# A change to a kernel

A Trainium2 kernel in raw Bass. Each change is traced through the code before it is run; then its result is given, and at the end why.

## The inputs

From the reference program:

~~~python
kernel_name = 'mk_vit_tower_d2_tok_img1024_r4_d17c4e'
~~~

The reference program's inputs, by name, type and shape:

~~~text
x: float32 [16, 3, 96, 96]
L0_tok_W: float32 [256, 768]
L0_tok_b: float32 [256]
L0_tok_cls_token: float32 [1, 1, 256]
L0_tok_pos_embed: float32 [1, 37, 256]
L0_attn_W_kv: float32 [256, 64]
L0_attn_g_kv: float32 [64]
L0_attn_W_kdec: float32 [64, 256]
L0_attn_W_vdec: float32 [64, 256]
L0_attn_W_q: float32 [256, 128]
L0_attn_W_qdec: float32 [128, 256]
L0_attn_W_krope: float32 [256, 512]
L0_attn_W_qrope: float32 [128, 512]
L0_attn_W_o: float32 [256, 256]
L0_ffn_shared_up: float32 [1, 256, 1024]
L0_ffn_shared_down: float32 [1, 1024, 256]
L0_ffn_routed_up: float32 [8, 256, 1024]
L0_ffn_routed_down: float32 [8, 1024, 256]
L0_ffn_router_w: float32 [256, 8]
L1_attn_w_in: float32 [256, 256]
L1_attn_w_x: float32 [256, 96]
L1_attn_w_dt: float32 [64, 256]
L1_attn_b_dt: float32 [256]
L1_attn_A_log: float32 [256, 16]
L1_attn_Dp: float32 [256]
L1_ffn_gate_weight: float32 [64, 256]
L1_ffn_e_bias: float32 [64]
L1_ffn_w1: float32 [64, 128, 256]
L1_ffn_w2: float32 [64, 256, 128]
L1_ffn_w3: float32 [64, 128, 256]
L1_ffn_shared_gate: float32 [256, 256]
L1_ffn_shared_up: float32 [256, 256]
L1_ffn_shared_down: float32 [256, 256]
~~~

## The kernel

This version passes the check below. Parts that the changes do not touch are left out, as marked.

~~~python
from contextlib import ExitStack
import numpy as np
import concourse.bass as bass
from concourse import mybir
F32 = mybir.dt.float32
BF16 = mybir.dt.bfloat16
ALU = mybir.AluOpType
ACT = mybir.ActivationFunctionType
AX = mybir.AxisListType
P = 128
B = 16
T = 37
NT = B * T
NTILE = -(-NT // P)
ROWS = [min(P, NT - P * t) for t in range(NTILE)]
NPAD = NTILE * P
HALF = NT // 2
# ... lines 18 to 26 left out
GROUPS = [(g * GR, min(GR, NT - g * GR)) for g in range(-(-NT // GR))]
# ... lines 28 to 30 left out
SCR_ROPE = 16 * NT + NG * NH * 32 + 2 * NT + 2 * NT + 4 * P
# ... lines 32 to 40 left out
ITEMS0 = (K0 * NT + (E0 - 1) * (TS - 1)) // TS
CHUNKS = -(-NT // TS)
# ... lines 43 to 53 left out
NDF, NDS, NS1 = 40, 40, 88
NLIST = NDF + NDS + NS1
MC = 128
LOOPS_MAX = 20
# ... lines 58 to 67 stand in the diff
ZEROED = 2
W1U = 2 * 2 * F1
W1C = W1U + D
REMOVED = -3e38
def vit_tower(nc, A, out):
    ctx = ExitStack()
    with ctx:
        def sb(name, shape, dt=F32):
            return ctx.enter_context(nc.sbuf_tensor(name, shape, dt))
# ... lines 77 to 92 left out
        before = sb("before", [P, 8, 8])
# ... lines 94 to 117 left out
        def views(*shapes):
            at, out_ = 0, []
            for rows, shape in shapes:
                n = int(np.prod(shape))
                v = scratch[0:rows, at:at + n]
# ... lines 123 to 127 left out
                at += n
            assert at <= SCR, at
# ... lines 130 to 133 left out
        patches = w0flat[:, 0:KP * NT].rearrange("p (k n) -> p k n", k=KP)
# ... lines 135 to 137 left out
        (qk, vpad, OT, kvn, qc, wkac, rt) = views(
            (P, (2, 4, 2, NT)), (GR, (NG, NH, 32)), (P, (2, NT)), (R_KV, (NT,)), (P, (NT,)), (R_KV, (4, P)),
            (P, (2, 4, NT)))
# ... lines 141 to 144 left out
        rt_c = w0dn[:, 0:2, :, :].rearrange("p s f d -> p (s f d)")[:, 0:4 * NT].rearrange("p (j n) -> p j n", j=4)
# ... lines 146 to 157 left out
        (hT0, xe, xeT, yT, ysb, yg, hTi) = views((P, (FT0, NT)), (HS, (SLOTS0, 2 * D)), (P, (SLOTS0, 2, TS)), (P, (2, TS)),
# ... lines 159 to 170 left out
        xrow = nc.dram_tensor("xrow", (NT, D), F32, kind="Internal").ap()
# ... lines 172 to 187 left out
        items = sb("items", [1, BEFORE_LAST + SLOTS0], mybir.dt.int32)
# ... lines 189 to 200 left out
        (u, dt, dtu, spa, spb, bT, cT, inpT, rest, barA, hs, hc, du, cb) = views(
            (P, (2, NT)), (P, (2, NT)), (P, (2, NT)), (P, (2, NT)), (P, (2, NT)),
            (NS, (NT,)), (NS, (NT,)), (NS, (NT,)), (96, (NT,)),
            (P, (BA, NT)), (P, (2, 2, NT)), (P, (RING, NT)), (P, (2, NT)), (P, (CROWS, NT)))
        rows_c = nc.dram_tensor("rows_c", (NS, NT), F32, kind="Internal").ap()
        inp3 = sb("inp3", [96, NT], BF16)
# ... lines 207 to 209 left out
        (silu_g, hT1, posm1, xe1, xeT1, ysp, hTs, sgs, acc_sb) = views(
            (P, (2, FIRST)), (P, (SLOTS1, NT)), (P, (NTILE, NR1 + 1)), (P, (2, 2, XGW)), (P, (2, 2 * MC)), (P, (2, D)),
            (P, (2, MC)), (P, (2, MC)), (P, (2, NTILE, D)))
        wsp = w0dn[:, :, :, :].rearrange("p s f d -> p (s f d)")[:, 0:GROUP * W1C].rearrange("p (q w) -> p q w", q=GROUP)
# ... lines 214 to 222 left out
        acc = [nc.dram_tensor(f"acc{q}", (XROWS, D), F32, kind="Internal").ap() for q in range(2)]
# ... lines 224 to 235 left out
        place = sb("place", [NR1, NS1])
        numbers = sb("numbers", [NR1, 3])
        kept = sb("kept", [NR1, 1])
        dense = sb("dense", [NR1, 2])
        active = sb("active", [NR1, 3])
        rank_n = sb("rank_n", [NR1, 3])
        onehot = sb("onehot", [NR1, NLIST])
# ... lines 243 to 249 stand in the diff
        attn2_in = sem("attn2_in")
        route_in = sem("route_in")
        scan_in = sem("scan_in")
# ... lines 253 to 280 left out
        yg_in = [[sem(f"yg_in{k}_{t}") for t in range(NTILE)] for k in range(K0)]
# ... lines 282 to 302 left out
        w1up_in = [sem(f"w1up_in{s}") for s in range(SLOTS1)]
        w1dn_in = [sem(f"w1dn_in{s}") for s in range(SLOTS1)]
        route1_mm, route1_step, lists_ready = sem("route1_mm"), sem("route1_step"), sem("lists_ready")
        gu_mm, silu_ready, hT_ready = sem("gu_mm"), sem("silu_ready"), sem("hT_ready")
        y1_mm, y1_taken, out_done = sem("y1_mm"), sem("y1_taken"), sem("out_done")
        items1_in, xg_in = sem("items1_in"), sem("xg_in")
        row_steps, oh_ready, l_mm, idx_ready = (sem(n) for n in ("row_steps", "oh_ready", "l_mm", "idx_ready"))
        xe1_in = [sem(f"xe1_in{q}") for q in range(2)]
        wsp_in = [sem(f"wsp_in{q}") for q in range(GROUP)]
        t_mm, xeT1_ready, su_mm, ssilu_ready = (sem(n) for n in ("t_mm", "xeT1_ready", "su_mm", "ssilu_ready"))
        hTs_ready, sy_mm, ysp_ready = (sem(n) for n in ("hTs_ready", "sy_mm", "ysp_ready"))
        acc_done = [sem(f"acc_done{q}") for q in range(2)]
        acc_in, acc_added = [sem(f"acc_in{q}") for q in range(2)], sem("acc_added")
# ... lines 316 to 318 left out
        def rows_landed(eng, n):
            eng.wait_ge(cb_in[n % 2 if n >= 2 else 0], 16 * (n // 2 + (n % 2 == 0)) if n >= 2 else 16)
        def low_product(eng, n):
            if n in BY_POOL:
                eng.wait_ge(hcg_ready, sum(k <= n for k in BY_POOL))
            else:
                eng.wait_ge(hc_ready, sum(k not in BY_POOL for k in range(n + 1)))
        def out_bank(x, grp):
            return 6 if grp == 2 and isinstance(x, int) and x < 2 else (4, 5, 4)[grp]
# ... lines 328 to 334 stand in the diff
                eng.wait_ge(xn_act, 2 * l + t - 1)
            else:
                eng.wait_ge(xn_ready, 3 * l + (3 if t == NTILE - 1 else t + 1))
        def normed_from(l, t):
            return h[:, t, :] if l < 3 else PS[:, t // 2, (t % 2) * D:(t % 2 + 1) * D]
        XT_BANK = (0, 2, 0, 3)
# ... lines 341 to 346 left out
        def _(sp):
# ... lines 348 to 379 left out
            for s in range(2):
                sp.dma_start(w1s[:, s, 0:W1U], A["w1"][NR1 + s, :, 0:W1U]).then_inc(w1up_in[s], 16)
                sp.dma_start(w1s[:, s, W1U:W1C], A["w1"][NR1 + s, :, W1U:W1C]).then_inc(w1dn_in[s], 16)
            for t in range(NTILE):
                xn_landed(sp, 1, t)
                sp.dma_start(xrow[t * P:t * P + ROWS[t], :], xn[0:ROWS[t], t, :]).then_inc(xg_in, 16)
            sp.wait_ge(items_ready, 1)
            for s in range(SLOTS0):
                e = sp.value_load(items[0:1, s:s + 1], min_val=1, max_val=E0 - 1)
# ... lines 389 to 391 left out
            iters0 = sp.value_load(items[0:1, ITERS_AT:ITERS_AT + 1], min_val=2, max_val=PAIRS0 + 1)
# ... lines 393 to 397 left out
            with sp.Fori(0, iters0 - 1) as i:
                for s in range(SLOTS0):
                    e = sp.value_load(items[0:1, bass.ds(i * SLOTS0 + (SLOTS0 + s), 1)], min_val=1, max_val=E0 - 1)
# ... lines 401 to 408 left out
            sp.dma_start(xg[NT:XROWS, :].rearrange("(p r) d -> p (r d)", r=2).rearrange("p (q w) -> p q w", w=2 * XGW // 4),
                         zeros[0:(XROWS - NT) // 2, 0:2 * XGW // 4].unsqueeze(1).broadcast_to(
                             [(XROWS - NT) // 2, 4, 2 * XGW // 4])).then_inc(xg_in, 16)
# ... lines 412 to 414 left out
            sp.dma_start(cb[:, 0:2, :], rows_c[0:2, :].unsqueeze(0).broadcast_to([P, 2, NT])).then_inc(cb_in[0], 16)
            for n in range(2, NS):
# ... lines 417 to 420 left out
                sp.dma_start(cb[:, n % CROWS, :], rows_c[n].unsqueeze(0).broadcast_to([P, NT])).then_inc(cb_in[n % 2], 16)
            for t in range(NTILE):
                xn_landed(sp, 3, t)
                sp.dma_start(xg[t * P:t * P + ROWS[t], 0:D], xn[0:ROWS[t], t, :]).then_inc(xg_in, 16)
            def load_up(d, x, s):
                e = sp.value_load(lists[0:1, d], min_val=0, max_val=NR1 - 1)
                sp.wait_ge(gu_mm, x * 2 - 2)
                sp.dma_start(w1s[:, s, 0:W1U], A["w1"][e, :, 0:W1U]).then_inc(w1up_in[s], 16)
                return e
            def load_down(e, x, s):
                sp.wait_ge(y1_mm, x * 3 - 3)
                sp.dma_start(w1s[:, s, W1U:W1C], A["w1"][e, :, W1U:W1C]).then_inc(w1dn_in[s], 16)
            def load_sparse(i, q):
                e = sp.value_load(lists[0:1, bass.ds(i * GROUP + (SE + q), 1)], min_val=0, max_val=NR1 - 1)
                sp.wait_ge(sy_mm, i * GROUP + (q + 1))
                sp.dma_start(wsp[:, q, :], A["w1"][e]).then_inc(wsp_in[q], 16)
            sp.wait_ge(route1_step, 3)
            first = [load_up(slice(FE + s, FE + s + 1), 2 + s, s) for s in range(SLOTS1)]
# ... lines 439 to 445 stand in the diff
            def load_experts(i, at, items):
                for s in range(SLOTS1):
                    x = i * 2 + (4 + s)
                    e = load_up(bass.ds(at(i, s), 1), x, s)
                    if items:
# ... lines 451 to 465 stand in the diff
        def rope_buffer(k):
            return rt_c if k % 3 == 2 else rt[:, k % 3]
        @block.gpsimd
        def _(pool):
            nc.gpsimd.memset(vpad[:, :, :, :], 0.0).then_inc(pool_zeroed, 1)
            nc.gpsimd.memset(zeros[:, :], 0.0).then_inc(pool_zeroed, 1)
            for k in range(7):
# ... lines 473 to 475 left out
                nc.gpsimd.tensor_tensor(qk[:, u % 2, m, 0, :], r[:, 0, :], r[:, 1, :], ALU.subtract)
# ... lines 477 to 485 left out
            for s in range(SLOTS0):
                pool.wait_ge(slots_ready, 2 + s)
                for j in range(2):
                    nc.gpsimd.indirect_dma_start(
                        xe[:, s, j * D:(j + 1) * D], None, xrow,
                        bass.IndirectOffsetOnAxis(ap=idx0[:, s, j:j + 1], axis=0)).then_inc(xe_in[s], 16)
# ... lines 492 to 494 left out
            for t in range(NTILE):
                for k in range(K0):
                    nc.gpsimd.indirect_dma_start(
                        rows_by_expert, bass.IndirectOffsetOnAxis(ap=slots[0:ROWS[t], k, t:t + 1], axis=0),
                        xn[0:ROWS[t], t, :], None).then_inc(sorted_out, 16)
            pool.wait_ge(items_ready, 2)
            iters0 = pool.value_load(items[0:1, ITERS_AT:ITERS_AT + 1], min_val=2, max_val=PAIRS0 + 1)
            pool.wait_ge(sorted_out, 16 * NTILE * K0)
            pool.wait_ge(tail_ready, 1)
            before_last = [pool.value_load(items[0:1, BEFORE_LAST + s:BEFORE_LAST + s + 1], min_val=0,
                                           max_val=PAIRS0) for s in range(SLOTS0)]
            with pool.Fori(0, iters0) as i:
# ... lines 507 to 512 left out
            def fetch(k):
                for t in range(NTILE):
                    nc.gpsimd.indirect_dma_start(
                        yg[0:ROWS[t], k, t, :], None, rows_by_expert,
                        bass.IndirectOffsetOnAxis(ap=slots[0:ROWS[t], k, t:t + 1], axis=0)).then_inc(yg_in[k][t], 16)
# ... lines 518 to 527 left out
            for q in range(2):
                for z in range(ZEROED):
                    pool.dma_start(acc[q][3 * P * z:3 * P * (z + 1), :].rearrange("(p r) d -> p r d", r=3),
                                   zeros[:, :].unsqueeze(1).broadcast_to([P, 3, D])).then_inc(acc_done[q], 16)
            pool.wait_ge(inp_part, 1)
            nc.gpsimd.tensor_tensor(rest[32:32 + NS, :], inpT, inp3[0:NS, :], ALU.subtract).then_inc(inp_rest, 1)
            pool.wait_ge(inp_part, 2)
            nc.gpsimd.tensor_tensor(rest[64:64 + NS, :], rest[32:32 + NS, :], inp3[32:32 + NS, :], ALU.subtract).then_inc(inp_rest, 1)
# ... lines 536 to 549 left out
            def passed():
                pool.sem_inc(pool_passed, 1)
                pool.wait_ge(pool_passed, 1)
            def gather_items(half):
                for q in range(2):
                    nc.gpsimd.indirect_dma_start(
# ... lines 556 to 566 stand in the diff
                    passed()
                    gather_items(1 - s)
                    for q in range(2):
                        pool.wait_ge(ysp_ready, hh * 2 + (2 + q + 1))
                        pool.wait_ge(acc_done[q], hh * 16 + 16 * ZEROED)
                        passed()
                        nc.gpsimd.indirect_dma_start(
# ... lines 574 to 585 stand in the diff
            def link(ins):
                steps[0] += 1
                ins.then_inc(act_step, 1)
                act.wait_ge(act_step, steps[0])
# ... lines 590 to 613 left out
            nc.scalar.activation(kvn, PS[0:R_KV, 4:6, :].rearrange("p b n -> p (b n)")[:, 0:NT], ACT.Copy,
# ... lines 615 to 688 left out
            iters0 = act.value_load(items[0:1, ITERS_AT:ITERS_AT + 1], min_val=2, max_val=PAIRS0 + 1)
            big = act.value_load(items[0:1, BIG_AT:BIG_AT + 1], min_val=1, max_val=PAIRS0)
# ... lines 691 to 696 left out
            with act.Fori(0, big) as i:
                gelus(i, TS)
            with act.Fori(big, iters0) as i:
# ... lines 700 to 739 left out
            for p, (a, b) in enumerate(ROUTER_PARTS):
                n, rows = ((2, P), (1, ROWS[4]))[p]
# ... lines 742 to 750 left out
            def silu_of(x, halves=(0, 1)):
                for n in halves:
                    c0, width = PARTS1[n]
                    silu_part(x, n, 2 * n, n + 1, c0, width).then_inc(silu_ready, 1)
            def silu_of_first(x, s):
                silu_part(x, s, 2 * s, 2, 0, FIRST).then_inc(silu_ready, 2)
            def keep_items(hh, q):
                act.wait_ge(t_mm, hh * 2 + (q + 1))
                nc.scalar.copy(xeT1[:, q, :], PS[:, 6 + q, 0:2 * MC]).then_inc(xeT1_ready, 1)
            act.sem_inc(ysp_ready, 2)
# ... lines 761 to 767 stand in the diff
                    nc.scalar.activation(sgs[:, q, :], PS[:, 6 + q, 2 * MC:3 * MC], ACT.Silu).then_inc(ssilu_ready, 1)
                for q in range(2):
                    act.wait_ge(sy_mm, hh * 2 + (GROUP + q + 1))
# ... lines 771 to 777 stand in the diff
                    keep_items(hh, 0)
# ... lines 779 to 794 stand in the diff
            def step(ins):
                steps[0] += 1
                ins.then_inc(dve_step, 1)
            def settle():
                dve.wait_ge(dve_step, steps[0])
            def link(ins):
                step(ins)
                settle()
            def layernorm(l, last_tile, first_of_last=None):
# ... lines 804 to 814 left out
                def normalize(t):
                    nc.vector.tensor_scalar(xn[:, t, :], normed_from(l, t), mv[:, t, 0:1], rstd[:, t:t + 1],
                                            ALU.subtract, ALU.mult).then_inc(xn_ready, 1)
# ... lines 818 to 854 left out
            for t in range(NTILE):
                step(nc.vector.tensor_tensor(h[0:ROWS[t], t, :], pos_rows[0:ROWS[t], t, :], cls_rows[0:ROWS[t], t, :], ALU.add))
            settle()
            def add_embedding(t):
                dve.wait_ge(embed_mm, t + 1)
                link(nc.vector.tensor_tensor(h[0:ROWS[t], t, :], PS[0:ROWS[t], t, 0:D], h[0:ROWS[t], t, :], ALU.add))
# ... lines 861 to 899 left out
            nc.vector.tensor_tensor(qk[:, 1, 3, 0, :], r[:, 0, :], r[:, 1, :], ALU.subtract)
# ... lines 901 to 973 left out
            nc.vector.tensor_tensor(lg0[:, :, :], logits, over_e(r5), ALU.subtract).then_inc(route0_step, 1)
# ... lines 975 to 1150 left out
            IB = [PS[:, 3 + 2 * q:5 + 2 * q, :].rearrange("p b n -> p (b n)")[:, 0:NT] for q in range(2)]
# ... lines 1152 to 1169 left out
            for x in (slice(0, 2 * P), slice(2 * P, NT)):
                nc.vector.tensor_tensor(hc[:, 3 + (NS - 1) % 3, x], hs[:, (NS - 1) % 2, 1, x], cb[:, (NS - 1) % CROWS, x],
                                        ALU.mult).then_inc(hc_ready, 1)
            def scanned_stats(t):
                dve.wait_ge(yscan_mm, t // 2 + 1)
                made = nc.vector.bn_stats(stats[0:ROWS[t], t, :], PS[0:ROWS[t], t // 2, (t % 2) * D:(t % 2 + 1) * D])
# ... lines 1176 to 1183 left out
            def hidden(x, slot, halves=(0, 1)):
                for n in halves:
                    c0, width = PARTS1[n]
                    dve.wait_ge(silu_ready, x * 2 + (n + 1))
                    nc.vector.tensor_tensor(hT1[:, slot, c0:c0 + width], silu_g[:, n, 0:width], PS[:, 2 * n + 1, 0:width],
                                            ALU.mult).then_inc(hT_ready, 1)
            def hidden_first(x, s):
                dve.wait_ge(silu_ready, x * 2 + 2)
                nc.vector.tensor_tensor(hT1[:, s, 0:FIRST], silu_g[:, s, 0:FIRST], PS[:, 2 * s + 1, 0:FIRST],
                                        ALU.mult).then_inc(hT_ready, 2)
            def add_output(x, gate, grps=(0, 1, 2), first=False):
                for grp in grps:
                    tiles = YG[grp]
                    dve.wait_ge(y1_mm, x * 3 + (grp + 1))
                    dve.wait_ge(y1_taken, x * 3 + (grp + 1))
                    for t in tiles:
                        y = PS[0:ROWS[t], out_bank(x, grp), (t % 2) * D:(t % 2 + 1) * D]
                        if gate is None:
                            last = nc.vector.tensor_tensor(h[0:ROWS[t], t, :], y, h[0:ROWS[t], t, :], ALU.add)
                        else:
                            last = nc.vector.scalar_tensor_tensor(h[0:ROWS[t], t, :], y, gate(t), h[0:ROWS[t], t, :],
                                                                  ALU.mult, ALU.add)
                    last.then_inc(y1_taken, 2 if first and grp == 1 else 1)
            dve.wait_ge(h_kept, 3)
            dve.sem_inc(y1_taken, 6)
            for p, (a, b) in enumerate(ROUTER_PARTS):
# ... lines 1210 to 1215 left out
            hidden(0, 0, (0,))
# ... lines 1217 to 1225 left out
            hidden(0, 0, (1,))
# ... lines 1227 to 1238 left out
            dve.wait_ge(route1_mm, 3)
            of_expert, of_early = PS[0:NR1, 7, N_AT:N_AT + 1], PS[0:NR1, 7, N_AT + 1:N_AT + 2]
            step(nc.vector.tensor_scalar(kept[:, :], of_expert, float(CAP), None, ALU.min))
# ... lines 1242 to 1256 stand in the diff
                    step(last)
                at += n
# ... lines 1259 to 1277 stand in the diff
            link(nc.vector.tensor_scalar(r5[:, :], r5[:, :], 1e-20, None, ALU.add))
            link(nc.vector.reciprocal(r5[:, :], r5[:, :]))
            link(nc.vector.tensor_scalar(r5[:, :], r5[:, :], SCALE1, None, ALU.mult))
# ... lines 1281 to 1285 left out
            nc.vector.scalar_tensor_tensor(gates1[:, :, 1:NR1 + 1], earlier, float(CAP), scores[:, :, :],
                                           ALU.is_lt, ALU.mult).then_inc(choice_ready, 1)
# ... lines 1288 to 1292 left out
            dve.wait_ge(lists_ready, 1)
            def gate_of(at):
                col = dve.value_load(lists[0:1, at], min_val=0, max_val=NR1 + 1)
                return lambda t: gates1[0:ROWS[t], t, :][:, bass.ds(col, 1)]
            def match_items(at, hh):
                for q in range(2):
                    col = dve.value_load(lists[0:1, at(q)], min_val=0, max_val=NR1)
                    if q == 0 and hh is not None:
                        dve.wait_ge(l_mm, hh + 1)
                    nc.vector.tensor_tensor(
                        oh[:, q, :, :], iota1[:, 0:MC].unsqueeze(1).broadcast_to([P, NTILE, MC]),
                        posm1[:, :, bass.ds(col, 1)].broadcast_to([P, NTILE, MC]), ALU.is_equal).then_inc(oh_ready, 1)
            def rows_of_items(n):
# ... lines 1306 to 1309 left out
                nc.vector.scalar_tensor_tensor(idx_nxt[:, :], got[:, :, 2], negslot[:, 0:1], found[:, :], ALU.mult,
                                               ALU.add).then_inc(idx_ready, 1)
            add_output(1, None)
            hidden(2, 0)
            dve.wait_ge(items1_in, 3 * 16)
            match_items(lambda q: slice(SCOL + q, SCOL + q + 1), None)
            it = gate_of(slice(FCOL, FCOL + 1))
            add_output(2, it, (0,))
            before_it, it = it, gate_of(slice(FCOL + 1, FCOL + 2))
            rows_of_items(1)
            hidden(3, 1, (0,))
# ... lines 1321 to 1327 stand in the diff
                hh = first_half(i, s)
                for q in range(2):
                    dve.wait_ge(acc_done[q], hh * 16 + 16 * (ZEROED - 1))
                dve.wait_ge(idx_ready, hh + 1)
                nc.vector.tensor_copy(idx_cur[:, s, :], idx_nxt[:, :]).then_inc(row_steps, 1)
                dve.wait_ge(row_steps, hh * 2 + 2)
                rows_of_items(hh + 2)
            def hidden_items(i, s):
                hh = first_half(i, s)
                for q in range(2):
                    col = dve.value_load(lists[0:1, bass.ds(i * GROUP + (SCOL + 2 * s + q), 1)], min_val=0, max_val=NR1)
# ... lines 1339 to 1383 stand in the diff
            def keep_busy(bank, n):
                for _ in range(n):
                    mm(PS[:, bank, :], zerosb[:, 0:P], zerosb[:, :], start=True, stop=True)
            def transpose_xn(l, tiles, fill=0):
                for t in tiles:
                    xn_landed(pe, l, t)
                    for c in range(2):
                        bank, at = (XT_BANK[l] + c, t) if t < NTILE - 1 else (XT_BANK[l] + 2, c)
                        last = nc.tensor.transpose(PS[:, bank, at * P:(at + 1) * P],
# ... lines 1393 to 1402 left out
            def embed(k, t):
                return mm(PS[0:ROWS[t], t, 0:D], patches[:, k, t * P:t * P + ROWS[t]], wtok[:, k, :], start=k == 0, stop=k == KP - 1)
# ... lines 1405 to 1665 left out
            for t in LATE:
                for f in range(FT0):
                    last = mm(PS[0:ROWS[t], t - LATE[0], 0:D], hT0[:, f, t * P:t * P + ROWS[t]], w0dn[:, SHARED, f, :],
# ... lines 1669 to 1709 left out
            def start_y():
                for bank in range(3):
                    mm(PS[:, bank, :], zerosb[:, 0:P], zerosb[:, :], start=True, stop=True, skip_group_check=True)
                for t in range(NTILE):
                    mm(PS[0:ROWS[t], t // 2, (t % 2) * D:(t % 2 + 1) * D], ident[0:ROWS[t], 0:ROWS[t]], h[0:ROWS[t], t, :],
                       start=False, stop=True, skip_group_check=True)
            def add_to_y(src, c, tiles=range(NTILE)):
                for t in tiles:
                    last = mm(PS[0:ROWS[t], t // 2, (t % 2) * D + c * P:(t % 2) * D + (c + 1) * P],
                              src[:, t * P:t * P + ROWS[t]], ident[:, :], start=False, stop=True, skip_group_check=True)
                return last
            def broadcast(bank, row, n, done, row_of=sel):
                mm(PS[:, bank, 0:512], row_of[:, n, :], row[:, 0:512], start=True, stop=True)
                mm(PS[:, bank + 1, 0:NT - 512], row_of[:, n, :], row[:, 512:NT], start=True, stop=True).then_inc(done, 1)
# ... lines 1724 to 1749 left out
            for p, (a, b) in enumerate(ROUTER_PARTS):
# ... lines 1751 to 1759 left out
            def expert_up_part(s, n, j, bank=None, done=1):
                c0, width = PARTS1[n]
                for c in range(2):
                    w = (2 * j + c) * F1
                    last = mm(PS[:, (2 * n if bank is None else bank) + j, 0:width], w1s[:, s, w:w + F1], xT[:, c, c0:c0 + width],
                              start=c == 0, stop=c == 1)
                if j == 1:
                    last.then_inc(gu_mm, done)
            def expert_up(s, halves=(0, 1)):
                for n in halves:
                    for j in range(2):
                        expert_up_part(s, n, j)
            def expert_down(s, x, grps=(0, 1, 2), first=False):
                for grp in grps:
                    tiles = YG[grp]
                    pe.wait_ge(hT_ready, x * 2 + (2 if grp == 2 or first else 1))
                    pe.wait_ge(y1_taken, x * 3 + ((grp + 1) if isinstance(x, int) and x < 2 else (3, 2, 4)[grp]))
                    for t in tiles:
                        last = mm(PS[0:ROWS[t], out_bank(x, grp), (t % 2) * D:(t % 2 + 1) * D],
                                  hT1[:, s, t * P:t * P + ROWS[t]], w1s[:, s, 4 * F1:4 * F1 + D],
                                  start=not (isinstance(x, int) and x < 2), stop=True, skip_group_check=True)
                    last.then_inc(y1_mm, 2 if first and grp == 1 else 1)
            for x in range(2):
                pe.wait_ge(w1up_in[x], 16)
                pe.wait_ge(w1dn_in[x], 16)
            pe.wait_ge(h_kept, 3)
            expert_up(0)
# ... lines 1787 to 1790 left out
            expert_down(0, 0)
# ... lines 1792 to 1795 left out
            expert_up_part(1, 0, 0)
            pe.wait_ge(route1_step, 1)
            mm(PS[0:NR1, 7, RANK_AT:RANK_AT + 3], upto[:, :], active[:, :], start=True, stop=True).then_inc(route1_mm, 1)
            expert_up_part(1, 0, 1)
# ... lines 1800 to 1806 stand in the diff
            last.then_inc(route1_mm, 1)
            expert_up(1, (1,))
            pe.wait_ge(lists_ready, 1)
            for t in range(NTILE):
                for s in range(t):
                    mm(PS[:, 7, NR1 * t:NR1 * (t + 1)], onesb[:, :], chosenb[:, s, :], start=s == 0, stop=False)
# ... lines 1813 to 1819 stand in the diff
                for c in range(2):
                    last = nc.tensor.transpose(PS[:, 6 + q, c * MC:(c + 1) * MC], xe1[:, s, q, c * P:(c + 1) * P], ident[:, :])
                last.then_inc(t_mm, 1)
            def find_rows(x, n):
                pe.wait_ge(y1_taken, x * 3 + 2)
                for q in range(2):
                    pe.wait_ge(oh_ready, n * 2 + (q - 1))
                    for t in range(NTILE + 1):
                        last = mm(PS[:, 5, 3 * q:3 * q + 3], oh[:, q, t, :] if t < NTILE else identb[:, :], tokens[:, t, :],
                                  start=t == 0, stop=t == NTILE)
                last.then_inc(l_mm, 1)
            def sparse_up(i, hh, s, q):
                pe.wait_ge(wsp_in[2 * s + q], i * 16 + 16)
                pe.wait_ge(xeT1_ready, hh * 2 + (q + 1))
                for j in range(2):
                    for c in range(2):
                        w = (2 * j + c) * F1
                        last = mm(PS[:, 6 + q, (2 + j) * MC:(3 + j) * MC], wsp[:, 2 * s + q, w:w + F1],
                                  xeT1[:, q, c * MC:(c + 1) * MC], start=c == 0, stop=c == 1)
                last.then_inc(su_mm, 1)
            def sparse_down(hh, s, q):
                pe.wait_ge(hTs_ready, hh * 2 + (q + 1))
                mm(PS[:, 6 + q, 0:D], hTs[:, q, :], wsp[:, 2 * s + q, W1U:W1C], start=True, stop=True).then_inc(sy_mm, 1)
            pe.sem_inc(sy_mm, GROUP)
            for s in range(2):
                x = 2 + s
                pe.wait_ge(w1up_in[s], 32)
                expert_up(s, (0,))
                if s == 1:
                    pe.wait_ge(items1_in, 3 * 16)
                    find_rows(x - 1, 1)
                    pe.wait_ge(hT_ready, 2 * (x - 1) + 2)
                expert_up(s, (1,))
                if s == 1:
                    pe.wait_ge(idx_ready, 1)
# ... lines 1855 to 1880 stand in the diff
                    expert_up_part(s, 0, 0, 2 * s)
                    transpose_rows(hh, s, 0)
                    expert_up_part(s, 0, 1, 2 * s, 2)
                    transpose_rows(hh, s, 1)
                    find_rows(x, hh + 2)
                    for q in range(2):
                        sparse_up(i, hh, s, q)
                    pe.wait_ge(w1dn_in[s], i * 16 + 48)
                    expert_down(s, x, (0,), True)
                    for q in range(2):
# ... lines 1891 to 1904 stand in the diff
    r = np.arange(GR)
    ok = (r[:, None] // T == r[None, :] // T) & (r[None, :] <= r[:, None])
    inv = (1.0 / 10000.0 ** (np.arange(0, RD, 2, dtype=np.float32) / RD)).astype(f)
# ... lines 1908 to 1920 left out
    before = np.broadcast_to(np.tril(np.ones((8, 8), f), -1), (P, 8, 8))
    valid = (np.arange(NPAD) < NT).astype(f).reshape(NTILE, P).T
# ... lines 1923 to 1925 left out
    tokens[:, :NTILE, 1] = P * np.arange(NTILE) - NT
    tokens[:, NTILE, 1] = NT
    tokens[:, :NTILE, 2] = 1
    early = (np.arange(NPAD) < FIRST).astype(f).reshape(NTILE, P).T
    return dict(validb=valid.astype(bf), upto=np.triu(np.ones((NR1, NR1), f)),
                early_b=np.stack([valid, early], 2).astype(bf),
                place=np.ascontiguousarray(np.broadcast_to(np.arange(1, NS1 + 1, dtype=f), (NR1, NS1))),
# ... lines 1933 to 1942 left out
def head_quads(w, a, b, at):
    o = np.zeros((w.shape[0], 4, 4, 32), w.dtype)
    w4 = w.reshape(w.shape[0], 4, 4, w.shape[1] // NH)
    for m in range(4):
        x = (at, 16 - at)[m % 2]
# ... lines 1948 to 1952 left out
def kernel(**inputs):
    import concourse.bacc as bacc
    from concourse.bass_utils import run_bass_kernel_spmd
    I = {k: np.asarray(v) for k, v in inputs.items()}
# ... lines 1957 to 1960 left out
    a["patchesT"] = px.reshape(KP, P, NT)
    a["W_tok"] = I["L0_tok_W"].T.reshape(KP, P, D)
    at = np.minimum(np.arange(NPAD), NT - 1) % T
    a["pos_rows"] = I["L0_tok_pos_embed"][0][at].reshape(NTILE, P, D).transpose(1, 0, 2)
    a["cls_rows"] = np.where(at[:, None] == 0, I["L0_tok_cls_token"][0], I["L0_tok_b"][None]).reshape(NTILE, P, D).transpose(1, 0, 2)
# ... lines 1966 to 2005 left out
    out = nc.dram_tensor("out_0", (NT, D), F32, kind="ExternalOutput").ap()
# ... lines 2007 to 2009 left out
~~~

## The check

Each version is built for the chip and then run in the instruction-level simulator with its race detector on. The run must end, and the outputs must be finite and agree with the reference within bounds. A version can fail by a data race, a semaphore race, a deadlock, NaN or inf, wrong values, a read of memory that it has not written, or a refusal by the build. The simulator fills memory that was never written with NaN and refuses most reads of bytes that still belong to an earlier tile.

## Change 1, to the kernel above

~~~diff
--- before.py
+++ after.py
@@ -58,10 +58,10 @@
 GROUP = 4
 XGW = D + NR1 + 2
 XROWS = 768
-FCOL, HCOL, SCOL = 1, 1 + NDF, 1 + NDF + NDS
+HCOL, FCOL, SCOL = 1, 1 + NDS, 1 + NDS + NDF
 FE, HE, SE = FCOL + NLIST, HCOL + NLIST, SCOL + NLIST
 LA_AT = 1 + 2 * NLIST
-LB_AT, LT_AT = LA_AT + 1, LA_AT + 2
+LB_AT, LF_AT = LA_AT + 1, LA_AT + 2
 FIRST = 384
 PARTS1 = ((0, FIRST), (FIRST, NT - FIRST))
 N_AT, RANK_AT, COLS_AT, SUMS_AT = 500, 502, 0, 176
@@ -243,7 +243,7 @@
         sums_f = sb("sums_f", [1, 4])
         loops_f = sb("loops_f", [1, 3])
         counts = sb("counts", [1, 2])
-        lists = sb("lists", [1, LT_AT + 1], mybir.dt.int32)
+        lists = sb("lists", [1, LF_AT + 1], mybir.dt.int32)
         patch_in = [sem(f"patch_in{k}") for k in range(KP)]
         pos_in = sem("pos_in")
         attn_in = sem("attn_in")
@@ -328,7 +328,10 @@
         def first_half(i, s):
             return i * 2 + s
         def loop_ends(eng):
-            return [eng.value_load(lists[0:1, at:at + 1], min_val=1, max_val=LOOPS_MAX) for at in (LA_AT, LB_AT, LT_AT)]
+            return [eng.value_load(lists[0:1, at:at + 1], min_val=1, max_val=LOOPS_MAX) for at in (LA_AT, LB_AT, LF_AT)]
+        def store_rows(eng, t):
+            eng.wait_ge(acc_added, 2 + (t // 2 + 1))
+            eng.dma_start(out[t * P:t * P + ROWS[t], :], h[0:ROWS[t], t, :]).then_inc(out_done, 16)
         LN_PARTS = ((0, 4), (4, NTILE))
         def xn_landed(eng, l, t):
             if t in (2, 3):
@@ -439,7 +442,7 @@
             for s in range(SLOTS1):
                 load_down(first[s], 2 + s, s)
             sp.wait_ge(lists_ready, 1)
-            wide, mixed, total = loop_ends(sp)
+            short, both, full = loop_ends(sp)
             sp.wait_ge(choice_ready, 2)
             sp.dma_start(xg[0:4 * P, D:XGW].rearrange("(t p) e -> p t e", p=P), gates1[:, 0:4, :]).then_inc(xg_in, 16)
             sp.dma_start(xg[4 * P:NT, D:XGW], gates1[0:ROWS[4], 4, :]).then_inc(xg_in, 16)
@@ -451,15 +454,17 @@
                         for q in range(2):
                             load_sparse(i, 2 * s + q)
                     load_down(e, x, s)
-            with sp.Fori(0, wide) as i:
-                load_experts(i, lambda i, s: i * 2 + (FE + 2 + s), True)
-            with sp.Fori(wide, mixed) as i:
-                load_experts(i, lambda i, s: (i - wide) * 2 + (HE + s), True)
-            with sp.Fori(mixed, total) as i:
-                load_experts(i, lambda i, s: (i - wide) * 2 + (HE + s), False)
-            for t in range(NTILE):
-                sp.wait_ge(acc_added, 2 + t // 2 + 1)
-                sp.dma_start(out[t * P:t * P + ROWS[t], :], h[0:ROWS[t], t, :]).then_inc(out_done, 16)
+            with sp.Fori(0, short) as i:
+                load_experts(i, lambda i, s: i * 2 + (HE + s), True)
+            with sp.Fori(short, both) as i:
+                load_experts(i, lambda i, s: (i - short) * 2 + (FE + 2 + s), True)
+            load_experts(both, lambda i, s: full * 2 + (FE + 2 + s), False)
+            for q in range(2):
+                sp.wait_ge(acc_done[q], both * 32 + 16 * ZEROED)
+                sp.dma_start(acc_sb[:, q, 0:4, :], acc[q][0:4 * P, :].rearrange("(t p) d -> p t d", p=P)).then_inc(acc_in[q], 16)
+                sp.dma_start(acc_sb[0:ROWS[4], q, 4, :], acc[q][4 * P:NT, :]).then_inc(acc_in[q], 16)
+            for t in (0, 2, 4):
+                store_rows(sp, t)
             sp.wait_ge(out_done, 16 * NTILE)
         KV_BANK = (0, 6, 7, 5, 1)
         WO_BANK = (6, 6, 6, 0, 1)
@@ -556,11 +561,11 @@
                         xe1[:, half, q, :], None, xg,
                         bass.IndirectOffsetOnAxis(ap=idx_nxt[:, q:q + 1], axis=0)).then_inc(xe1_in[q], 16)
             pool.wait_ge(lists_ready, 1)
-            _, mixed, _ = loop_ends(pool)
+            _, both, _ = loop_ends(pool)
             pool.wait_ge(xg_in, ROWS_IN + 16 * (1 + NTILE + 2))
             pool.wait_ge(idx_ready, 1)
             gather_items(0)
-            with pool.Fori(0, mixed) as i:
+            with pool.Fori(0, both) as i:
                 for s in range(2):
                     hh = first_half(i, s)
                     pool.wait_ge(idx_ready, hh + 2)
@@ -574,12 +579,7 @@
                             acc[q], bass.IndirectOffsetOnAxis(ap=idx_cur[:, s, q:q + 1], axis=0),
                             ysp[:, q, :], None, compute_op=ALU.add).then_inc(acc_done[q], 16)
             for q in range(2):
-                pool.wait_ge(acc_done[q], mixed * 32 + 16 * ZEROED)
-                passed()
-                pool.dma_start(acc_sb[:, q, 0:4, :], acc[q][0:4 * P, :].rearrange("(t p) d -> p t d", p=P)).then_inc(acc_in[q], 16)
-                pool.dma_start(acc_sb[0:ROWS[4], q, 4, :], acc[q][4 * P:NT, :]).then_inc(acc_in[q], 16)
-            for q in range(2):
-                pool.wait_ge(xe1_in[q], mixed * 32 + 16)
+                pool.wait_ge(xe1_in[q], both * 32 + 16)
         @block.scalar
         def _(act):
             steps = [0]
@@ -761,7 +761,7 @@
             for x in range(4):
                 silu_of(x)
             act.wait_ge(lists_ready, 1)
-            wide, mixed, total = loop_ends(act)
+            short, both, full = loop_ends(act)
             def finish_items(hh):
                 for q in range(2):
                     act.wait_ge(su_mm, hh * 2 + (q + 1))
@@ -771,7 +771,14 @@
                     act.wait_ge(acc_done[q], hh * 16 + 16 * ZEROED)
                     nc.scalar.activation(ysp[:, q, :], PS[:, 6 + q, 0:D], ACT.Copy,
                                          scale=gate_cur[:, q:q + 1]).then_inc(ysp_ready, 1)
-            with act.Fori(0, wide) as i:
+            with act.Fori(0, short) as i:
+                for s in range(2):
+                    hh = first_half(i, s)
+                    keep_items(hh, 0)
+                    silu_of_first(i * 2 + (4 + s), s)
+                    keep_items(hh, 1)
+                    finish_items(hh)
+            with act.Fori(short, both) as i:
                 for s in range(2):
                     hh = first_half(i, s)
                     silu_of(i * 2 + (4 + s), (0,))
@@ -779,16 +786,10 @@
                     silu_of(i * 2 + (4 + s), (1,))
                     keep_items(hh, 1)
                     finish_items(hh)
-            with act.Fori(wide, mixed) as i:
-                for s in range(2):
-                    hh = first_half(i, s)
-                    keep_items(hh, 0)
-                    silu_of_first(i * 2 + (4 + s), s)
-                    keep_items(hh, 1)
-                    finish_items(hh)
-            with act.Fori(mixed, total) as i:
-                for s in range(2):
-                    silu_of_first(i * 2 + (4 + s), s)
+            for s in range(2):
+                silu_of(both * 2 + (4 + s))
+            for t in (1, 3):
+                store_rows(act, t)
         @block.vector
         def _(dve):
             steps = [0]
@@ -1242,15 +1243,15 @@
             link(nc.vector.tensor_scalar(dense[:, 0:1], of_expert, float(MC), None, ALU.is_gt))
             step(nc.vector.tensor_tensor(dense[:, 1:2], of_early, kept[:, :], ALU.is_ge))
             link(nc.vector.scalar_tensor_tensor(active[:, 2:3], of_expert, 0.0, dense[:, 0:1], ALU.is_gt, ALU.subtract))
-            step(nc.vector.tensor_tensor(active[:, 1:2], dense[:, 1:2], dense[:, 0:1], ALU.mult))
-            nc.vector.scalar_tensor_tensor(active[:, 0:1], dense[:, 1:2], 0.5, dense[:, 0:1], ALU.is_lt,
+            step(nc.vector.tensor_tensor(active[:, 0:1], dense[:, 1:2], dense[:, 0:1], ALU.mult))
+            nc.vector.scalar_tensor_tensor(active[:, 1:2], dense[:, 1:2], 0.5, dense[:, 0:1], ALU.is_lt,
                                            ALU.mult).then_inc(route1_step, 1)
             dve.wait_ge(route1_step, 1)
             settle()
             dve.wait_ge(route1_mm, 4)
             link(nc.vector.tensor_copy(rank_n[:, :], PS[0:NR1, 7, RANK_AT:RANK_AT + 3]))
             at = 0
-            for k, n in enumerate((NDF, NDS, NS1)):
+            for k, n in enumerate((NDS, NDF, NS1)):
                 last = nc.vector.tensor_scalar(onehot[:, at:at + n], place[:, 0:n], rank_n[:, k:k + 1], active[:, k:k + 1],
                                                ALU.is_equal, ALU.mult)
                 if k < 2:
@@ -1259,19 +1260,20 @@
             last.then_inc(route1_step, 1)
             dve.wait_ge(route1_mm, 5)
             cols = PS[0:1, 7, COLS_AT:COLS_AT + NLIST]
-            nc.vector.tensor_scalar(lists[:, FE:FE + NLIST], cols, -1.0, 0.0, ALU.add, ALU.max).then_inc(route1_step, 1)
+            nc.vector.tensor_scalar(lists[:, HE:HE + NLIST], cols, -1.0, 0.0, ALU.add, ALU.max).then_inc(route1_step, 1)
             step(nc.vector.memset(lists[:, 0:1], NR1 + 1))
-            step(nc.vector.tensor_copy(lists[:, FCOL:FCOL + NLIST], cols))
+            step(nc.vector.tensor_copy(lists[:, HCOL:HCOL + NLIST], cols))
             at = SUMS_AT
-            for k, n in enumerate((NDF // 2, NDS // 2, NS1 // GROUP)):
+            for k, n in enumerate((NDS // 2, NDF // 2, NS1 // GROUP)):
                 step(nc.vector.tensor_reduce(sums_f[:, k:k + 1], PS[0:1, 7, at:at + n], AX.X, ALU.add))
                 at += n
             settle()
-            link(nc.vector.tensor_scalar(loops_f[:, 0:1], sums_f[:, 0:1], -1.0, 1.0, ALU.add, ALU.max))
-            step(nc.vector.scalar_tensor_tensor(loops_f[:, 1:2], loops_f[:, 0:1], 1.0, sums_f[:, 2:3], ALU.add, ALU.max))
-            link(nc.vector.tensor_tensor(sums_f[:, 3:4], loops_f[:, 0:1], sums_f[:, 1:2], ALU.add))
-            link(nc.vector.scalar_tensor_tensor(loops_f[:, 2:3], loops_f[:, 1:2], 1.0, sums_f[:, 3:4], ALU.add, ALU.max))
-            nc.vector.tensor_copy(lists[:, LA_AT:LT_AT + 1], loops_f[:, :]).then_inc(lists_ready, 1)
+            step(nc.vector.tensor_scalar(sums_f[:, 3:4], sums_f[:, 1:2], -2.0, 1.0, ALU.add, ALU.max))
+            link(nc.vector.tensor_scalar(loops_f[:, 0:1], sums_f[:, 0:1], 1.0, None, ALU.max))
+            link(nc.vector.tensor_tensor(loops_f[:, 1:2], loops_f[:, 0:1], sums_f[:, 3:4], ALU.add))
+            link(nc.vector.tensor_tensor(loops_f[:, 1:2], loops_f[:, 1:2], sums_f[:, 2:3], ALU.max))
+            link(nc.vector.tensor_tensor(loops_f[:, 2:3], loops_f[:, 1:2], loops_f[:, 0:1], ALU.subtract))
+            nc.vector.tensor_copy(lists[:, LA_AT:LF_AT + 1], loops_f[:, :]).then_inc(lists_ready, 1)
             hidden(1, 1)
             link(nc.vector.scalar_tensor_tensor(scores[:, :, :], tmp[:, :, :], REMOVED, scores[:, :, :], ALU.is_equal, ALU.mult))
             link(nc.vector.tensor_reduce(r5[:, :], scores[:, :, :], AX.X, ALU.add))
@@ -1321,7 +1323,7 @@
             add_output(2, before_it, (1, 2))
             hidden(3, 1, (1,))
             add_output(3, it, (0,))
-            wide, mixed, total = loop_ends(dve)
+            short, both, full = loop_ends(dve)
             def match_next(i, s):
                 match_items(lambda q: bass.ds(i * GROUP + (SCOL + 2 * s + 2 + q), 1), first_half(i, s))
             def take_rows(i, s):
@@ -1339,45 +1341,49 @@
                     dve.wait_ge(ssilu_ready, hh * 2 + (q + 1))
                     nc.vector.tensor_copy(gate_cur[:, q:q + 1], xe1[:, s, q, bass.ds(col + D, 1)])
                     nc.vector.tensor_tensor(hTs[:, q, :], sgs[:, q, :], PS[:, 6 + q, 3 * MC:4 * MC], ALU.mult).then_inc(hTs_ready, 1)
-            with dve.Fori(0, wide) as i:
+            add_output(3, it, (1, 2))
+            with dve.Fori(0, short) as i:
                 for s in range(2):
                     x = i * 2 + (4 + s)
                     match_next(i, s)
-                    before_it, it = gate_of(bass.ds(i * 2 + (FCOL + 1 + s), 1)), gate_of(bass.ds(i * 2 + (FCOL + 2 + s), 1))
-                    hidden(x, s, (0,))
-                    add_output(i * 2 + (3 + s), before_it, (1, 2))
-                    hidden(x, s, (1,))
-                    take_rows(i, s)
-                    hidden_items(i, s)
-                    add_output(x, it, (0,))
-            it = gate_of(bass.ds(wide * 2 + (FCOL + 1), 1))
-            add_output(wide * 2 + 3, it, (1, 2))
-            def gate_of_first(i, s):
-                return gate_of(bass.ds((i - wide) * 2 + (HCOL + s), 1))
-            with dve.Fori(wide, mixed) as i:
-                for s in range(2):
-                    x = i * 2 + (4 + s)
-                    match_next(i, s)
-                    it = gate_of_first(i, s)
+                    it = gate_of(bass.ds(i * 2 + (HCOL + s), 1))
                     take_rows(i, s)
                     hidden_first(x, s)
                     hidden_items(i, s)
                     add_output(x, it, (0, 1), True)
-            with dve.Fori(mixed, total) as i:
-                its = [gate_of_first(i, s) for s in range(2)]
+            def gate_of_full(n, s):
+                return gate_of(bass.ds(n * 2 + (FCOL + 2 + s), 1))
+            with dve.Fori(short, both) as i:
                 for s in range(2):
-                    hidden_first(i * 2 + (4 + s), s)
-                for s in range(2):
-                    add_output(i * 2 + (4 + s), its[s], (0, 1), True)
-            dve.wait_ge(y1_taken, total * 6 + 15)
+                    x = i * 2 + (4 + s)
+                    match_next(i, s)
+                    it = gate_of_full(i - short, s)
+                    hidden(x, s)
+                    take_rows(i, s)
+                    hidden_items(i, s)
+                    add_output(x, it)
+            def add_items(q, a, b):
+                nc.vector.tensor_tensor(h[:, a:b, :], h[:, a:b, :], acc_sb[:, q, a:b, :], ALU.add).then_inc(acc_added, 1)
+            def add_items_of_last(q):
+                nc.vector.tensor_tensor(h[0:ROWS[4], 4, :], h[0:ROWS[4], 4, :], acc_sb[0:ROWS[4], q, 4, :], ALU.add).then_inc(acc_added, 1)
+            x = both * 2 + 4
+            its = [gate_of_full(full, s) for s in range(2)]
+            hidden(x, 0)
+            add_output(x, its[0], (0,))
+            hidden(x + 1, 1, (0,))
+            add_output(x, its[0], (1, 2))
+            hidden(x + 1, 1, (1,))
+            dve.wait_ge(y1_taken, both * 6 + 18)
             dve.wait_ge(acc_in[0], 32)
-            nc.vector.tensor_tensor(h[:, 0:4, :], h[:, 0:4, :], acc_sb[:, 0, 0:4, :], ALU.add).then_inc(acc_added, 1)
-            nc.vector.tensor_tensor(h[0:ROWS[4], 4, :], h[0:ROWS[4], 4, :], acc_sb[0:ROWS[4], 0, 4, :], ALU.add).then_inc(acc_added, 1)
+            add_items(0, 0, 4)
+            add_items_of_last(0)
             dve.wait_ge(acc_added, 2)
+            add_output(x + 1, its[1])
+            dve.wait_ge(y1_taken, both * 6 + 21)
             dve.wait_ge(acc_in[1], 32)
-            for t in (0, 2):
-                nc.vector.tensor_tensor(h[:, t:t + 2, :], h[:, t:t + 2, :], acc_sb[:, 1, t:t + 2, :], ALU.add).then_inc(acc_added, 1)
-            nc.vector.tensor_tensor(h[0:ROWS[4], 4, :], h[0:ROWS[4], 4, :], acc_sb[0:ROWS[4], 1, 4, :], ALU.add).then_inc(acc_added, 1)
+            add_items(1, 0, 2)
+            add_items(1, 2, 4)
+            add_items_of_last(1)
         @block.tensor
         def _(pe):
             mm = nc.tensor.matmul
@@ -1800,7 +1806,7 @@
             pe.wait_ge(route1_step, 2)
             mm(PS[0:1, 7, COLS_AT:COLS_AT + NLIST], numbers[:, 1:2], onehot[:, :], start=True, stop=True)
             at, begin = SUMS_AT, 0
-            for n, w in ((NDF, 2), (NDS, 2), (NS1, GROUP)):
+            for n, w in ((NDS, 2), (NDF, 2), (NS1, GROUP)):
                 last = mm(PS[0:1, 7, at:at + n // w], numbers[:, 2:3],
                           onehot[:, begin:begin + n].rearrange("p (i s) -> p i s", s=w)[:, :, 0], start=True, stop=True)
                 at, begin = at + n // w, begin + n
@@ -1813,7 +1819,7 @@
                 last = mm(PS[:, 7, NR1 * t:NR1 * (t + 1)], upperb[:, :], chosenb[:, t, :], start=t == 0, stop=True)
             last.then_inc(route1_mm, 1)
             expert_down(1, 1)
-            wide, mixed, total = loop_ends(pe)
+            short, both, full = loop_ends(pe)
             def transpose_rows(hh, s, q):
                 pe.wait_ge(xe1_in[q], hh * 16 + 16)
                 pe.wait_ge(ysp_ready, hh * 2 + (q + 1))
@@ -1855,26 +1861,8 @@
                     expert_down(1 - s, x - 1, (1, 2))
                 pe.wait_ge(w1dn_in[s], 32)
                 expert_down(s, x, (0,))
-            with pe.Fori(0, wide) as i:
-                for s in range(2):
-                    hh, x = first_half(i, s), i * 2 + (4 + s)
-                    pe.wait_ge(w1up_in[s], i * 16 + 48)
-                    expert_up(s, (0,))
-                    pe.wait_ge(idx_ready, hh + 1)
-                    expert_down(1 - s, i * 2 + (3 + s), (1, 2))
-                    transpose_rows(hh, s, 0)
-                    expert_up(s, (1,))
-                    transpose_rows(hh, s, 1)
-                    find_rows(x, hh + 2)
-                    for q in range(2):
-                        sparse_up(i, hh, s, q)
-                    pe.wait_ge(w1dn_in[s], i * 16 + 48)
-                    expert_down(s, x, (0,))
-                    for q in range(2):
-                        sparse_down(hh, s, q)
-            pe.wait_ge(idx_ready, wide * 2 + 1)
-            expert_down(1, wide * 2 + 3, (1, 2))
-            with pe.Fori(wide, mixed) as i:
+            expert_down(1, 3, (1, 2))
+            with pe.Fori(0, short) as i:
                 for s in range(2):
                     hh, x = first_half(i, s), i * 2 + (4 + s)
                     pe.wait_ge(w1up_in[s], i * 16 + 48)
@@ -1891,14 +1879,33 @@
                         sparse_down(hh, s, q)
                     pe.wait_ge(idx_ready, hh + 2)
                     expert_down(s, x, (1,), True)
-            with pe.Fori(mixed, total) as i:
+            with pe.Fori(short, both) as i:
                 for s in range(2):
+                    hh, x = first_half(i, s), i * 2 + (4 + s)
                     pe.wait_ge(w1up_in[s], i * 16 + 48)
-                    for j in range(2):
-                        expert_up_part(s, 0, j, 2 * s, 2)
-                for s in range(2):
+                    expert_up(s, (0,))
+                    transpose_rows(hh, s, 0)
+                    expert_up(s, (1,))
+                    transpose_rows(hh, s, 1)
+                    find_rows(x, hh + 2)
+                    for q in range(2):
+                        sparse_up(i, hh, s, q)
                     pe.wait_ge(w1dn_in[s], i * 16 + 48)
-                    expert_down(s, i * 2 + (4 + s), (0, 1), True)
+                    expert_down(s, x, (0,))
+                    for q in range(2):
+                        sparse_down(hh, s, q)
+                    pe.wait_ge(idx_ready, hh + 2)
+                    expert_down(s, x, (1, 2))
+            for s in range(2):
+                x = both * 2 + (4 + s)
+                pe.wait_ge(w1up_in[s], both * 16 + 48)
+                expert_up(s, (0,))
+                if s == 1:
+                    expert_down(0, x - 1, (1, 2))
+                expert_up(s, (1,))
+                pe.wait_ge(w1dn_in[s], both * 16 + 48)
+                expert_down(s, x, (0,))
+            expert_down(1, both * 2 + 5, (1, 2))
 def shape_constants():
     bf = np.dtype("bfloat16")
     f = np.float32
~~~

### Trace

1. Hunks in order.
- Constants: HCOL=1, FCOL=41, SCOL=81, so HE=169, FE=209, SE=249. LT_AT becomes LF_AT.
- `loop_ends` returns short, both, full. `store_rows` is new.
- SP: short loop, full loop, one peeled pair, accumulator loads into `acc_sb`, stores of tiles 0, 2, 4.
- Pool: the `acc_sb` loads go; the loop ends at `both`.
- ACT: loops reordered, peeled pair, stores of tiles 1, 3.
- DVE: `active` columns swapped, list order and loop counts changed, loops reordered, new tail with `acc_in`, `acc_added`, `y1_taken`.
- PE: `sums` order, loops reordered, peeled pair; banks 0-7.

2. List layout. `active[:, 0:1]` is now `dense[:, 1:2]` times `dense[:, 0:1]` (short) and `active[:, 1:2]` is the rest (full). `onehot`, PE's sums and DVE's reduces all run NDS, NDF, NS1. `lists[:, HE:HE+NLIST]` covers 169..336 and `lists[:, HCOL:...]` covers 1..168, so all three parts are filled under the new names. `first = [load_up(slice(FE + s...` reads 209 and 210 after `route1_step` 3, which that write raises. LA_AT is 337, LF_AT 339, and the tile has 340 columns.

3. Counts. short = max(S,1). `sums_f[:, 3:4]` = max(F-2,1). `both` = max(short + that, sparse groups), and `full` = both - short, at least 1. Each dependent line follows a `link`, and `link` on `loops_f[:, 0:1]` also settles the preceding `step`. Full pairs: pair 0 before the loops, pairs 1..full in `(i - short) * 2 + (FE + 2 + s)`, pair full+1 in `full * 2 + (FE + 2 + s)`. For F=5: full=3, pairs 0, 1-3, 4. For F=1: full=1, and pairs 1 and 2 read zero entries, giving expert 0 with gate column 0. Can full run past its 40 entries? That needs full*2+3 above 39, so full at least 19 under LOOPS_MAX=20. Only 20 loops with short=1 would reach it; NR1 and the counts are on omitted lines, so this remains a small data-dependent risk. The largest index is below 340, so bounds hold.

4. `y1_taken`. It starts at 6. `add_output(1, None)` adds 3 and x=2, 3 add 6: 15 before the loops. Each later expert adds 3, the short form as 1+2. After `both` trips: both*6+15. The peeled x adds 3, and `dve.wait_ge(y1_taken, both * 6 + 18)` is met exactly; x+1 makes 21, as waited. No constant is off.

5. Short loop, first trip (x=4, hh=0). `add_output(3, it, (1, 2))` now precedes it, and PE issues `expert_down(1, 3, (1, 2))` before its loop. `idx_ready` 1 was awaited in the prologue, so bank 5 is free of the first row search. PE `find_rows(4, 2)` waits `y1_taken` 14, which x=3 group 1 supplies, and `oh_ready` 3 and 4, which `match_next` supplies. `rows_of_items(2)` then gets `l_mm` 2. `expert_down` group 0 waits 15. Every needed increment is issued before its consumer on the opposing queue.

6. Full loop, a middle trip. PE: up half 0, transpose 0, up half 1, transpose 1, search, sparse up, down group 0, sparse down, `idx_ready` hh+2, down groups 1 and 2. ACT: half-0 silu, `keep_items(hh, 0)`, half 1, `keep_items(hh, 1)`, `finish_items`. DVE: match, `hidden(x, s)`, `take_rows`, `hidden_items`, `add_output(x, it)`. Does a circle form? `hidden` needs both up halves, both before PE's search; `take_rows` needs the search; its `y1_taken` 3x+2 was met by x-1. PE's sparse down needs `hidden_items`, which precedes `add_output`. Group 2 waits 3x+4, raised by group 0 of the same `add_output`. No circle.

7. PSUM reuse. `expert_up` has no wait on banks 0-3 itself. In the full loop the preceding `expert_down(s, x, (1, 2))` waited `hT_ready` x*2+2, so ACT and DVE have read all four banks. After short the same value is waited by `first`. Bank 4 group 2 waits for group 0's reader; bank 5 group 1 waits `idx_ready`, after DVE read the search. The Trainium skill's PSUM page asks for guards per bank and quadrant, and these are semaphores on the readers' own completion. Banks 6 and 7 are written by the next transpose only after `ysp_ready`.

8. Peeled pair, x=2*both+4. PE: up(0), down(0, x, group 0); up(1, half 0); down(0, x, 1 and 2); up(1, half 1); down(1, x+1, 0); down(1, 1 and 2). Half 0 of x+1 overwrites banks 0,1 after group 0 waited `hT_ready` 2x+1; half 1 follows group 2's wait of 2x+2. DVE: `hidden(x, 0)`, output group 0, hidden half 0, output groups 1 and 2, hidden half 1. PE's group 2 needs DVE's group 0, issued earlier; DVE's hidden half 0 needs PE's up(1, half 0), also earlier. PE's group 0 of x+1 waits 3x+6, equal to both*6+18. It completes without waiting on the accumulator.

9. Weight loads. `w1up_in[s]` is 16 then 32 before the loops, and trip i gives i*16+48; the peel asks `both * 16 + 48`, its own load. `load_up` waits `gu_mm` 2x-2 and `load_down` `y1_mm` 3x-3, the finish of x-2 in that slot. Sparse loads stop at trip both-1, matching ACT, PE and Pool.

10. Accumulator. `acc_done[q]` gets 32 from zeroing and 16 per half, 32+32*both at the end, exactly SP's wait. Pool holds each scatter until the earlier one finished, so one increment is outstanding. The Trainium skill's DMA page says a dependent DMA must await the first one's completion semaphore; SP does. Is the removed `passed()` missed? It ordered Pool's own queue, and SP's wait sits on SP. `acc_sb` is written only after all items, and DVE waits 32 on `acc_in[q]`, both loads.

11. Output. `add_items(0, 0, 4)` and `add_items_of_last(0)` make `acc_added` 2, and DVE waits it before `add_output(x + 1)` touches h. Then 21 is awaited, and the three last adds give 3, 4, 5. Tiles 0,1 wait 3; 2,3 wait 4; 4 waits 5. That holds across SP and ACT. `out_done` is awaited only at its full 80, so the mix of two queues is harmless.

12. Forecast. Counts, bank guards and list order all close. The riskiest new access is SP's read of `acc`, closed by `sp.wait_ge(acc_done[q], both * 32 + 16 * ZEROED)`; next is the in-place add to h between the peeled experts, closed by `y1_taken` both*6+18 and `acc_added` 2. What is left is list overflow with unusual counts and omitted lines. A pass is expected.

Verdict before the run: it passes the check (chance of passing: 85 in 100).

### Result

The version failed with a semaphore race.

~~~text
SemaphoreRace: DVE (I-3146) waits for semaphore $251 acc_done0 >= 16, which can be met by Pool (I-1080) (incremented it to 16) and also by Pool (I-1081) (incremented it to 32): on hardware the wait may pass after either.
~~~

## Trying a fix

The message sets the DVE wait for `acc_done0 >= 16` against two Pool increments, I-1080 to 16 and I-1081 to 32. The wait is `hh * 16 + 16 * (ZEROED - 1)` in `take_rows` at `hh` 0; the increments come from the two zeroing DMAs of `acc[0]`, issued with no wait between them. Previously `hidden(x, s, (1,))` preceded the first `take_rows`, behind ACT's `keep_items(hh, 0)`, PE's transpose and Pool's gather, which likely ordered both zeroings first. The change runs the short loop first, where `take_rows(i, s)` precedes `hidden_first(x, s)`, so that chain is gone. The second increment must follow the wait or the counted first increment, unless DVE is already ordered after both zeroings. Ordering the zeroings on Pool supplies this for both `q` and keeps the new loop order; a larger count in `take_rows` would also await later scatters.

~~~diff
--- before.py
+++ after.py
@@ -533,4 +533,6 @@
             for q in range(2):
                 for z in range(ZEROED):
+                    if z > 0:
+                        pool.wait_ge(acc_done[q], 16 * z)
                     pool.dma_start(acc[q][3 * P * z:3 * P * (z + 1), :].rearrange("(p r) d -> p r d", r=3),
                                    zeros[:, :].unsqueeze(1).broadcast_to([P, 3, D])).then_inc(acc_done[q], 16)
~~~

Pool issues the second zeroing of each accumulator only after its first reached 16, so the increment to 32 is ordered after the one that DVE's wait counts. Counts stay 32 before the scatters, and each scatter already follows Pool's wait for the earlier total. The new wait depends only on a DMA already issued, so it adds no circle. A second race in the reordered loops or the new tail could still have been hidden. Chance of passing: 80 in 100.

The patched version passed the check.

The run confirms the patch: each accumulator's zeroing DMAs now follow one another, which cures the fault for the check; the patched version was not run on a chip. Given up is the overlap of each `acc[q]`'s two zeroings, and Pool's later instructions wait too. Moving `take_rows` behind `hidden_first` is another place, untested.

## Why change 1 failed

For a wait for at least a count, an uncounted increment is safe if ordered after the wait or after the counted increments; the race detector enforces this. The Trainium skill's DMA page warns that DMAs in flight on one semaphore can fill each other's count. Before the change, the gather behind `hidden(x, s, (1,))` likely counted for the checker as ordering both zeroings (not run). At hh=0 no scatter has yet read `idx_cur`, and zeroing never reads it.

On a chip. Only the checker objects to this; by the code and the pages no harm to the result on a chip follows (not run).

The trace in hindsight. Step 10 left the gap. Its count, "`acc_done[q]` gets 32 from zeroing and 16 per half", is right, but "so one increment is outstanding" holds only for the scatters; during zeroing two can be outstanding for each `q`, and step 10 tested only waits for full totals. The partial wait in `take_rows` was never quoted or evaluated. Step 5 ran the first short trip without it, and step 6 treated `take_rows` only as needing the row search.

Putting hh=0 and `ZEROED` = 2 into that wait gives part of the zeroing's total. Setting the removed wide loop beside the new short loop would then have shown what `take_rows` no longer follows. Step 12's "Counts, bank guards and list order all close" is therefore false. The counts in steps 4, 8 and 9 stand; the list-overflow risk of step 3 is not what the message reports, and the patched version leaves those lines unchanged.

To carry over. When loops are reordered so that another body runs the first trip, evaluate every semaphore wait in that body at hh=0. Where such a wait asks for part of what several DMAs add to one semaphore, it is safe if each increment that it does not count is ordered after the wait or after the increments that it counts, or if the waiting engine is already ordered after all of these increments.
